# A change to a kernel

A Trainium2 kernel in raw Bass. Each change is traced through the code before it is run; then its result is given, and at the end why.

## The inputs

From the reference program:

~~~python
kernel_name = 'mk_xattn_seq_d4_seqx_r8_0d7540'
~~~

The reference program's inputs, by name, type and shape:

~~~text
x: float32 [8, 128, 128]
ctx_1024: float32 [8, 128, 128]
mask_BxS2_ff1: float32 [8, 128]
L0_xattn_wq: float32 [128, 128]
L0_xattn_wk: float32 [128, 128]
L0_xattn_wv: float32 [128, 128]
L0_xattn_wo: float32 [128, 128]
L0_xattn_bo: float32 [128]
L0_xattn_ln_gamma: float32 [128]
L0_xattn_ln_beta: float32 [128]
L1_xattn_wq: float32 [128, 1024]
L1_xattn_wk: float32 [128, 1024]
L1_xattn_wv: float32 [128, 1024]
L1_xattn_wo: float32 [1024, 128]
L1_xattn_norm_w: float32 [128]
L2_xattn_qkv_w: float32 [384, 128]
L2_xattn_sa_out_w: float32 [128, 128]
L2_xattn_sa_out_b: float32 [128]
L2_xattn_r_w1: float32 [128, 128]
L2_xattn_r_b1: float32 [128]
L2_xattn_r_w2: float32 [1, 128]
L2_xattn_r_b2: float32 [1]
L2_xattn_ca_in_w: float32 [384, 128]
L2_xattn_ca_in_b: float32 [384]
L2_xattn_ca_out_w: float32 [128, 128]
L2_xattn_ca_out_b: float32 [128]
L2_xattn_ff_w1: float32 [512, 128]
L2_xattn_ff_b1: float32 [512]
L2_xattn_ff_w2: float32 [128, 512]
L2_xattn_ff_b2: float32 [128]
L2_xattn_n1_g: float32 [128]
L2_xattn_n1_b: float32 [128]
L2_xattn_n2_g: float32 [128]
L2_xattn_n2_b: float32 [128]
L2_xattn_n3_g: float32 [128]
L2_xattn_n3_b: float32 [128]
L3_xattn_Wq: float32 [16, 128, 8]
L3_xattn_bq: float32 [16, 8]
L3_xattn_Wk: float32 [16, 128, 8]
L3_xattn_bk: float32 [16, 8]
L3_xattn_Wv: float32 [16, 128, 8]
L3_xattn_bv: float32 [16, 8]
L3_xattn_Wo: float32 [128, 128]
L3_xattn_bo: float32 [128]
L3_xattn_gamma: float32 [128]
L3_xattn_beta: float32 [128]
~~~

## The kernel

This version passes the check below. Parts that the changes do not touch are left out, as marked.

~~~python
from contextlib import ExitStack
import numpy as np
import concourse.bass as bass
from concourse import mybir
P = 128
B = 8
T = B * P
HALF = T // 2
PAIR = 2 * P
H = 16
E = 8
HD = 64
NT = H * HD // P
FF = 512
BLOCK = 64
G = 32
# ... lines 17 to 36 left out
N_MAT = _at
# ... lines 38 to 41 left out
def build(nc, xt_d, x_d, ctxt_d, mask_d, wmat_d, wcol_d, wrow_d, out_d):
    ctx = ExitStack()
    with ctx:
        def sb(name, shape, dt=F32):
            return ctx.enter_context(nc.sbuf_tensor(name, shape, dt))
        sems = {}
        def sem(name):
            if name not in sems:
                sems[name] = ctx.enter_context(nc.semaphore(name))
            return sems[name]
        wmat = sb("wmat", [P, N_MAT])
# ... lines 53 to 57 left out
        resid = sb("resid", [P, B, P])
        xn = sb("xn", [P, B, P])
        xnT = sb("xnT", [P, T])
        ctxT = sb("ctxT", [P, T])
        qT = sb("qT", [P, T])
        kT = sb("kT", [P, 2, T])
# ... lines 64 to 70 stand in the diff
        vpad = sb("vpad", [P, 2, 8, TWO])
        osum = sb("osum", [P, 2, PAIR])
        onorm = sb("onorm", [P, 2, P])
        onT = sb("onT", [P, 2, P])
        rsum = sb("rsum", [P, 2, H])
        maxs = sb("maxs", [P, 2, H])
        mres = sb("mres", [P, 2, 2, H])
# ... lines 78 to 80 left out
        stats = sb("stats", [P, B, 2])
        rstd = sb("rstd", [P, B])
# ... lines 83 to 95 left out
        identF = sb("identF", [P, P])
        identB = sb("identB", [P, P], BF16)
        causal = sb("causal", [P, 2, P], BF16)
        psum = ctx.enter_context(nc.psum_tensor("psum", [P, 8, 512], F32))
# ... lines 100 to 102 left out
        def bank(n, k=1):
            return psum[:, n, :] if k == 1 else psum[:, n:n + k, :].rearrange("p a n -> p (a n)")
        def mat(name):
            return wmat[:, MAT_AT[name][0]:MAT_AT[name][1]]
# ... lines 107 to 109 left out
        def row(name, n=1):
            i = ROWS.index(name)
            return wrow[:, i * P:(i + 1) * P].unsqueeze(1).broadcast_to([P, n, P])
        def tok(ap):
            return ap.rearrange("p (b t) -> p b t", t=P)
        def rg(j):
            return slice(G * j, G * j + G)
        def bt(b):
            return slice(b * P, b * P + P)
        class Layer:
# ... lines 120 to 129 left out
            def past(self, what, n):
                return sem(what), sum(self.PER[what][:self.at]) + n
        L0 = Layer("L0", 0, "0", E ** -0.5, vall, ctxT, ctxT)
        L2 = Layer("L2", 1, "2", P ** -0.5, vall, xnT, xnT)
# ... lines 134 to 161 left out
        FREED = {(0, 1): [(sem("kaug_out"), 1)],
                 (10, 1): [(sem("xnT_T2"), 2)], (11, 0): [L2.past("k_out", 2), L2.past("q_out", 2)],
                 (11, 1): [L2.past("v_out", 2)],
                 (13, 0): [LC.past("k_out", 1)], (13, 1): [LC.past("v_out", 1)],
                 (14, 0): [LC.past("k_out", 2)], (16, 0): [LC.past("v_out", 2)],
                 (17, 1): [L3.past("v_out", 1)], (18, 0): [L3.past("k_out", 1)],
                 (19, 1): [L3.past("v_out", 2)], (20, 0): [L3.past("k_out", 2)]}
        def freed(n, half, what, count):
            FREED.setdefault((n, half), []).append((what, count))
        for _n in range(B):
            if 2 <= _n <= 5:
# ... lines 173 to 178 stand in the diff
        freed(22, 1, sem("xnT_TF"), 1)
        freed(23, 0, sem("h_act"), 2)
        freed(23, 0, sem("h_dve"), 2)
        freed(23, 1, sem("ff_read"), 1)
        for _p in range(1, 4):
            freed(22 + 2 * _p, 0, sem("h_act"), 2 * _p + 2)
            freed(22 + 2 * _p, 0, sem("h_dve"), 2 * _p + 2)
            freed(22 + 2 * _p, 1, sem("ff_read"), _p + 1)
            if _p < 3:
                freed(23 + 2 * _p, 0, sem("xnT_T3"), _p + 1)
                freed(23 + 2 * _p, 1, *L3.past("q_out", _p + 1))
        freed(29, 0, sem("xnT_T3"), 4)
        freed(29, 1, *L3.past("q_out", 4))
        def S_ready(e, n, half):
# ... lines 193 to 195 left out
            if n == B:
                e.wait_ge(L1("exp_done"), 2 * B - 1 + half)
# ... lines 198 to 210 left out
                e.wait_ge(sem("exp_done"), 2 * n + half)
# ... lines 212 to 226 left out
        def pe_scores(e, n, half, m, mhalf):
# ... lines 228 to 257 left out
            if m is not None:
# ... lines 259 to 263 left out
                for i in range(4):
                    for a in range(2):
                        j = 2 * mhalf + a
                        mm = e.matmul(bank(4 + a)[:, bt(i)], sel[rg(j), i, :], mrow[rg(j), m % 2, :],
                                      start=False, stop=True, skip_group_check=True)
                mm.then_inc(sem("T_mm"), 1)
# ... lines 270 to 272 left out
        def pe_V(e, n):
            e.wait_ge(sem("exp_done"), 2 * n + 2)
            e.wait_ge(sem("vpad_in"), n + 1)
            if n >= 2:
                e.wait_ge(sem("z_read"), n - 1)
            if n == 0:
# ... lines 279 to 284 stand in the diff
                        pt = probs_of(n, half)[:, bt(2 * c + a)]
                        mm = e.matmul(o_bank(n)[rg(c), bt(half)], vpad[:, n % 2, 4 * half + c, G * a:G * a + G], pt,
                                      start=(a == 0), stop=(a == 1), skip_group_check=True)
            mm.then_inc(sem("V_mm"), 1)
        def pe_back(e, n):
            e.wait_ge(sem("osum"), n + 1)
            for half in range(2):
                mm = e.transpose(o_bank(n)[:, bt(2 + half)], osum[:, n % 2, bt(half)], identF[:, :])
            mm.then_inc(sem("back_mm"), 1)
        def pe_onT(e, n):
            e.wait_ge(sem("onorm"), n + 1)
            e.transpose(o_bank(n)[:, 0:P], onorm[:, n % 2, :], identF[:, :]).then_inc(sem("onT_mm"), 1)
        def pe_z(e, n):
            e.wait_ge(sem("onT"), n + 1)
            e.matmul(o_bank(n)[:, P:2 * P], onT[:, n % 2, :], mat(layer(n).o),
                     start=True, stop=True).then_inc(sem("z_mm"), 1)
        def pe_attn(e, steps, lo, hi, even, odd):
# ... lines 302 to 328 left out
             .then_inc(sem("exp_done"), 1)
        def act_osum(e, n):
            e.wait_ge(sem("V_mm"), n + 1)
            if n >= 2:
                e.wait_ge(sem("back_mm"), n - 1)
            e.copy(osum[:, n % 2, :], o_bank(n)[:, 0:PAIR]).then_inc(sem("osum"), 1)
        def act_onT(e, n):
            e.wait_ge(sem("onT_mm"), n + 1)
            if n >= 2:
                e.wait_ge(sem("z_mm"), n - 1)
            e.copy(onT[:, n % 2, :], o_bank(n)[:, 0:P]).then_inc(sem("onT"), 1)
        def act_attn(e, steps, lo, hi, even, odd):
            for s in steps:
                n1, n2, n3 = at(s - 1, lo, hi), at(s - 2, lo, hi), at(s - 3, lo, hi)
                if n3 is not None:
                    act_osum(e, n3)
                if n2 is not None:
                    act_exp(e, n2, 1)
                if n1 is not None:
                    act_mrow(e, n1)
                even(s)
                if n1 is not None:
                    act_exp(e, n1, 0)
                odd(s)
                if n3 is not None:
                    act_onT(e, n3)
# ... lines 355 to 379 left out
        def pool_attn(e, steps, lo, hi, extra):
            for s in steps:
                n, n1 = at(s, lo, hi), at(s - 1, lo, hi)
                if n1 is not None:
                    pool_v(e, n1)
                extra(s)
                if n is not None:
                    pool_split(e, n)
# ... lines 388 to 394 left out
        def dve_norm(e, n):
            o = o_bank(n)[:, PAIR:2 * PAIR].rearrange("p (h r) -> p h r", h=H)
            e.wait_ge(sem("back_mm"), n + 1)
            e.reciprocal(rsum[:, n % 2, :], o[:, :, ROW_SUM]).then_inc(sem("rsum"), 1)
            e.wait_ge(sem("rsum"), n + 1)
            if n >= 2:
                e.wait_ge(sem("onT_mm"), n - 1)
            e.tensor_tensor(onorm[:, n % 2, :].rearrange("p (h d) -> p h d", h=H), o[:, :, 0:E],
                            rsum[:, n % 2, :].unsqueeze(2).broadcast_to([P, H, E]), ALU.mult)\
             .then_inc(sem("onorm"), 1)
        def dve_z(e, n):
            L, b = layer(n), n % B
            e.wait_ge(sem("z_mm"), n + 1)
            e.wait_ge(sem(f"resid_{L.n}"), b // 4 + 1 if L in (L0, L2) else b // 2 + 1)
            e.tensor_tensor(x[:, b, :], o_bank(n)[:, P:2 * P], resid[:, b, :], ALU.add)\
             .then_inc(sem("z_read"), 1)
            dve_stats(e, L.n, b, sem("z_read"), n - b)
        def dve_stats(e, n, b, ready, past=0):
            e.wait_ge(ready, past + b + 1)
            e.bn_stats(stats6[:, b, :], x[:, b, :]).then_inc(sem(f"bn_{n}"), 1)
            e.wait_ge(sem(f"bn_{n}"), b + 1)
            e.bn_aggr(stats[:, b, :], stats6[:, b, :]).then_inc(sem(f"stats_{n}"), 1)
        def dve_attn(e, steps, lo, hi, even, odd):
            for s in steps:
                n, n3, n4 = at(s, lo, hi), at(s - 3, lo, hi), at(s - 4, lo, hi)
                if n is not None:
                    dve_max(e, n, 0)
                even(s)
                if n3 is not None:
                    dve_norm(e, n3)
                if n4 is not None:
                    dve_z(e, n4)
                if n is not None:
                    dve_max(e, n, 1)
                odd(s)
# ... lines 430 to 433 left out
        def pool_rstd(e, n, src, kind, eps, b0, nb):
            done = sem(f"rs_{n}")
            rs = rstd[:, b0:b0 + nb]
            count = 2 * (b0 // nb)
            e.wait_ge(sem(f"stats_{src}"), b0 + nb)
            if kind == "rms":
                e.wait_ge(sem(f"msq_{n}"), count + 2)
                var = meansq[:, b0:b0 + nb]
            else:
                var = stats[:, b0:b0 + nb, 1]
            e.tensor_scalar(rs, var, eps, None, ALU.add).then_inc(done, 1)
# ... lines 445 to 453 stand in the diff
        def dve_xn(e, n, kind, b0, nb):
            e.wait_ge(sem(f"rs_{n}"), 2 * (b0 // nb) + 2)
            for b in range(b0, b0 + nb):
                if kind == "rms":
                    e.tensor_scalar(xn[:, b, :], x[:, b, :], rstd[:, b:b + 1], None, ALU.mult)\
                     .then_inc(sem(f"xn_{n}"), 1)
                else:
                    e.tensor_scalar(xn[:, b, :], x[:, b, :], stats[:, b, 0:1], rstd[:, b:b + 1],
                                    ALU.subtract, ALU.mult).then_inc(sem(f"xn_{n}"), 1)
        def pe_turn(e, n, b0, nb, to, plain=False):
            if plain:
                e.wait_ge(sem("ff_read"), b0 // nb + 1)
            else:
                e.wait_ge(sem(f"xn_{n}"), b0 + nb)
            for b in range(nb):
                mm = e.transpose(bank(to)[:, bt(b)], (x if plain else xn)[:, b0 + b, :], identF[:, :])
            mm.then_inc(sem(f"turn_{n}"), 1)
        def act_turn(e, n, b0, nb, to, gain=None, bias=None):
            e.wait_ge(sem(f"turn_{n}"), b0 // nb + 1)
            e.activation(xnT[:, b0 * P:(b0 + nb) * P], bank(to)[:, 0:nb * P], ACT.Identity,
                         scale=col(gain) if gain else 1.0, bias=col(bias) if bias else 0.0)\
             .then_inc(sem(f"xnT_{n}"), 1)
        def pe_proj(e, L, name, b0, nb, to, c0=0):
            src = xnT if name == "q" else L.k_in
            for j in range(4):
                mm = e.matmul(bank(to)[rg(j), c0:c0 + nb * P], mat(L.q if name == "q" else L.k)[:, j::4],
                              src[:, b0 * P:(b0 + nb) * P], start=True, stop=True)
            mm.then_inc(sem(f"{name}_mm"), 1)
        def pe_v(e, L, g, to):
            for b in range(4):
                mm = e.matmul(bank(to)[:, bt(b)], L.v_in[:, bt(4 * g + b)], mat(L.v), start=True, stop=True)
            mm.then_inc(sem("v_mm"), 1)
        def act_proj(e, L, name, b0, nb, to, c0=0):
# ... lines 487 to 491 left out
        def act_v(e, L, g, to):
            e.wait_ge(*L.past("v_mm", g + 1))
            e.copy(L.vall[:, 4 * g:4 * g + 4, :], tok(bank(to))).then_inc(sem("v_out"), 1)
        def dve_v(e, L, g, to):
            e.wait_ge(*L.past("v_mm", g + 1))
            e.tensor_tensor(L.vall[:, 4 * g:4 * g + 4, :], tok(bank(to)), row(L.bv, 4), ALU.add)\
             .then_inc(sem("v_out"), 1)
        def dve_kept(e, name, g, src):
            out = qT if name == "q" else kT[:, L2.slot, :]
            e.tensor_tensor(
                out[:, g * HALF:(g + 1) * HALF].rearrange("p (b c t) -> p b c t", c=2, t=BLOCK),
                src.rearrange("p (b c t) -> p b c t", c=2, t=BLOCK),
                keep[:, :].unsqueeze(1).unsqueeze(3).broadcast_to([P, 4, 2, BLOCK]),
                ALU.mult).then_inc(sem(f"{name}_out"), 1)
        def send_rows(e, L, name, b0, nb, some=range(4)):
            e.wait_ge(*L.past(f"{name}_out", b0 // nb + 1))
            src = qT if name == "q" else kT[:, L.slot, :]
            to = qm if name == "q" else km[L.slot]
# ... lines 510 to 537 stand in the diff
            e.matmul(bank(to), ctxT[:, bt(c // 2)], mat("v1")[:, c % 2 * 512:(c % 2 + 1) * 512],
                     start=True, stop=True).then_inc(L1("v_mm"), 1)
# ... lines 540 to 579 stand in the diff
        def pe_out1(e, b, half):
# ... lines 581 to 642 stand in the diff
                e.wait_ge(L1("turn_mm"), 2 * b + half - 1)
            for s in range(8):
                ins = e.activation(probs[:, half, bt(s)], bank(2 * half, 2)[:, bt(s)],
                                   ACT.Exp, bias=maxs[:, b % 2, 8 * half + s:8 * half + s + 1])
            ins.then_inc(L1("exp_done"), 1)
        def act_pT1(e, b, half):
            e.wait_ge(L1("turn_mm"), 2 * b + half + 1)
            if b >= 1:
                e.wait_ge(L1("pv_mm"), 2 * b + half - 1)
# ... lines 652 to 704 stand in the diff
                e.wait_ge(sem("split_done"), B)
            e.tensor_reduce(maxs[:, b % 2, 8 * half:8 * half + 8],
                            bank(2 * half, 2).rearrange("p (h k) -> p h k", k=P), AX.X, ALU.max, negate=True)\
             .then_inc(L1("max_done"), 1)
        def dve_norm1(e, b, half):
# ... lines 710 to 713 left out
            e.wait_ge(L1("exp_done"), n)
            e.tensor_reduce(sums, p8, AX.X, ALU.add).then_inc(L1("sum"), 1)
            e.wait_ge(L1("sum"), n)
# ... lines 717 to 738 stand in the diff
                more(b, 1)
                if b + 1 < B:
                    dve_max1(e, b + 1, 1)
                more(b, 2)
        hT = mat("a1").rearrange("p (w c t) -> p w c t", w=2, c=4)
        def pe_f1(e, p):
            e.wait_ge(sem("xnT_TF"), p + 1)
            for c in range(4):
                mm = e.matmul(bank(c // 2)[:, c % 2 * PAIR:(c % 2 + 1) * PAIR], mat("f1")[:, bt(c)],
                              xnT[:, p * PAIR:(p + 1) * PAIR], start=True, stop=True)
                if c % 2:
                    mm.then_inc(sem("h_mm"), 1)
# ... lines 751 to 760 left out
        def pe_f2(e, p):
            e.wait_ge(sem("h_act"), 2 * p + 2)
            e.wait_ge(sem("h_dve"), 2 * p + 2)
            for b in range(2):
                for c in range(4):
                    mm = e.matmul(bank(2)[:, bt(b)], hT[:, p % 2, c, bt(b)], mat("f2")[:, bt(c)],
                                  start=(c == 0), stop=(c == 3))
            mm.then_inc(sem("f2_mm"), 1)
        def dve_ff(e, p):
            e.wait_ge(sem("f2_mm"), p + 1)
            e.wait_ge(sem("resid_FF"), p + 1)
            bs = slice(2 * p, 2 * p + 2)
            e.tensor_tensor(x[:, bs, :], tok(bank(2)[:, 0:PAIR]), resid[:, bs, :], ALU.add).then_inc(sem("ff_read"), 1)
        def free(e, s, odd):
            n = before(s + 1) if odd else before(s)
            e.wait_ge(sem("max_done"), 2 * n + 1 if odd else 2 * n + 2)
# ... lines 777 to 791 left out
            e.dma_start(wcol[:, :], wcol_d).then_inc(sem("in_cols"), 16)
            e.dma_start(x[:, :, :], x_d).then_inc(sem("in_x"), 16)
            e.dma_start(wrow[:, :], wrow_d.partition_broadcast(P)).then_inc(sem("in_rows"), 16)
            e.dma_start(wmat[:, c2:c3], wmat_d[:, c2:c3]).then_inc(sem("in_a1"), 16)
            e.dma_start(wmat[:, c3:N_MAT], wmat_d[:, c3:N_MAT]).then_inc(sem("in_w2"), 16)
# ... lines 797 to 821 left out
        def _(e):
# ... lines 823 to 827 left out
                            base=0, pattern=[[-1, P]], channel_multiplier=1).then_inc(sem("identF"), 1)
# ... lines 829 to 838 left out
            def extra0(s):
# ... lines 840 to 844 left out
                if s == 2:
                    e.wait_ge(sem("in_rows"), 16)
                    for g in range(2):
                        pool_resid(e, "L0", "bo_0", 4 * g, 4, "in_x", 16)
                if s in (3, 4, 5, 6):
# ... lines 850 to 868 stand in the diff
                    e.wait_ge(L1("s_mm"), 2 * B)
                    e.memset(km0[:, s - 8, :], 0.0).then_inc(sem("km0_zero"), 1)
                if 13 <= s <= 19 and s % 2:
                    pool_rstd(e, "TC", "L2", "ln", 1e-5, s - 13, 2)
# ... lines 873 to 886 left out
        def _(e):
            e.wait_ge(sem("identF"), 1)
# ... lines 889 to 905 left out
            for b in range(B):
                mm = e.transpose(kb[:, bt(b)], up[:, b, :], identB[:, :])
            mm.then_inc(sem("kaug_mm"), 1)
            e.wait_ge(sem("in_v1"), 16)
            e.wait_ge(*L0.past("v_out", 1))
            pe_v1(e, 0, v1_bank(0))
            e.wait_ge(*L0.past("k_out", 2))
            pe_v1(e, 1, v1_bank(1))
            e.wait_ge(*L0.past("q_out", 2))
            pe_v1(e, 2, v1_bank(2))
            e.wait_ge(*L0.past("v_out", 2))
# ... lines 917 to 919 left out
            def even0(s):
                if s == 1:
                    e.wait_ge(L1("v_out"), 3)
                    pe_v1(e, 6, v1_bank(6))
# ... lines 924 to 942 stand in the diff
                        e.wait_ge(L1("v_out"), c - 3)
                        pe_v1(e, c, v1_bank(c))
                if s == 1:
                    free(e, s, 1)
                    pe_v1(e, 7, v1_bank(7))
# ... lines 948 to 976 stand in the diff
                    pe_proj(e, L2, "k", 0, 4, 7)
                if (b, place) == (6, 0):
# ... lines 979 to 982 left out
                if (b, place) == (6, 1):
# ... lines 984 to 989 left out
                if (b, place) == (6, 4):
                    e.wait_ge(*L2.past("v_out", 1))
# ... lines 992 to 1025 left out
            def odd2(s):
# ... lines 1027 to 1040 left out
                if 14 <= s <= 20 and s % 2 == 0:
                    free(e, s, 1)
                    e.wait_ge(sem("xnT_TC"), (s - 14) // 2 + 1)
                    pe_proj(e, LC, "q", s - 14, 2, 0)
                if 22 <= s <= 28 and s % 2 == 0:
                    free(e, s, 1)
                    pe_f1(e, (s - 22) // 2)
                if 23 <= s <= 29 and s % 2:
# ... lines 1049 to 1055 stand in the diff
        @block.scalar
        def _(e):
            e.dma_start(mrows[:, :], mask_d.rearrange("(b t) -> b t", t=P)).then_inc(sem("in_mrows"), 16)
            e.dma_start(xnT[:, 0:HALF], xt_d[:, 0:HALF]).then_inc(sem("in_xT0"), 16)
            c0, c1, c2 = MAT_AT["v0"][0], MAT_AT["v1"][0], MAT_AT["a1"][0]
            e.dma_start(wmat[:, c0:c1], wmat_d[:, c0:c1]).then_inc(sem("in_v0"), 16)
            e.dma_start(wmat[:, c1:c2], wmat_d[:, c1:c2]).then_inc(sem("in_v1"), 16)
            e.dma_start(xnT[:, HALF:T], xt_d[:, HALF:T]).then_inc(sem("in_xT1"), 16)
# ... lines 1064 to 1067 left out
            act_proj(e, L0, "q", 4, 4, 6)
            act_v(e, L0, 1, 7)
            e.wait_ge(sem("kaug_mm"), 1)
            e.copy(kaug[:, :], bank(3).bitcast(BF16)).then_inc(sem("kaug_out"), 1)
            for c in range(4):
                act_v1(e, c, v1_bank(c))
            def even0(s):
                if s == 1:
# ... lines 1076 to 1089 stand in the diff
                    act_v1(e, 5, v1_bank(5))
                if s == 1:
# ... lines 1092 to 1111 stand in the diff
                    e.wait_ge(sem("r_mm"), 1)
                    e.activation(small[:, 6:8], bank(7)[:, 0:2], ACT.Relu, bias=col("r_b1"))\
                     .then_inc(sem("r_hidden"), 1)
                if (b, place) == (6, 2):
                    act_v(e, L2, 0, 7)
            act_l1(e, during1)
            e.wait_ge(sem("in_bias"), 64)
            def even2(s):
# ... lines 1120 to 1125 left out
                if 22 <= s <= 28 and s % 2 == 0:
                    if s > 22:
                        e.wait_ge(*L3.past("q_mm", (s - 22) // 2))
# ... lines 1129 to 1145 left out
        def _(e):
# ... lines 1147 to 1164 left out
            e.tensor_tensor(mu[:, 1, :], mu[:, 0, :], part[0][:, :, 0], ALU.subtract).then_inc(u, 1)
# ... lines 1166 to 1168 left out
            e.tensor_tensor(mu[:, 2, :], mu[:, 1, :], part[1][:, :, 0], ALU.subtract).then_inc(u, 1)
# ... lines 1170 to 1172 left out
            e.wait_ge(sem("identF"), 1)
            e.tensor_reduce(group[:, :], identF[:, :].rearrange("p (j c) -> p c j", c=G), AX.X, ALU.add)\
             .then_inc(c, 1)
            e.wait_ge(c, 1)
            e.tensor_reduce(pick[:, 0:1], group[:, 0:3], AX.X, ALU.add).then_inc(c, 1)
            e.tensor_reduce(pick[:, 4:8], group[:, 0:12].rearrange("p (k i) -> p i k", i=4), AX.X, ALU.add)\
             .then_inc(c, 1)
            e.wait_ge(c, 3)
# ... lines 1181 to 1210 stand in the diff
                    e.wait_ge(*L2.past("k_mm", 1))
                    r = sem("router")
                    e.tensor_copy(kept[:, 2, :], bank(7)).then_inc(r, 1)
                    e.wait_ge(r, 1)
                    e.tensor_reduce(small[:, 2:4], kept[:, 2, 0:P].rearrange("p (c t) -> p c t", c=2),
                                    AX.X, ALU.add).then_inc(r, 1)
                    e.wait_ge(r, 2)
                    e.tensor_scalar(small[:, 4:6], small[:, 2:4], 1.0 / BLOCK, None, ALU.mult).then_inc(r, 1)
                    e.tensor_copy(mat("v1")[:, 0:P], col("r_w2").broadcast_to([P, P])).then_inc(sem("r_hidden"), 1)
                if (b, place) == (6, 0):
                    e.wait_ge(sem("r_mm"), 2)
                    k = sem("keep")
                    e.tensor_scalar(keep[:, :], bank(7)[:, 0:2], col("r_b2"), 0.0, ALU.add, ALU.is_gt).then_inc(k, 1)
# ... lines 1224 to 1229 left out
                    e.tensor_scalar(keepr[:, 1, :], keepr[:, 0, :], -NEG, None, ALU.mult).then_inc(t, 1)
# ... lines 1231 to 1241 left out
                if (b, place) == (6, 2):
                    e.wait_ge(*L2.past("q_mm", 1))
                    dve_kept(e, "q", 0, bank(7))
                if (b, place) == (7, 1):
                    e.wait_ge(L1("exp_done"), 2 * B)
                    dve_max(e, B, 0)
                if (b, place) == (7, 2):
                    dve_max(e, B, 1)
# ... lines 1250 to 1256 stand in the diff
                    dve_v(e, L3, (s - 17) // 2, 2)
                if 23 <= s <= 29 and s % 2:
                    dve_ff(e, (s - 23) // 2)
            def output(b0):
                bs, n = slice(b0, b0 + 2), b0 // 2
                dve_xn(e, "N3", "ln", b0, 2)
                e.wait_ge(sem("xn_N3"), b0 + 2)
                e.tensor_tensor(xn[:, bs, :], xn[:, bs, :], row("g_3", 2), ALU.mult).then_inc(sem("aff3"), 1)
                e.wait_ge(sem("aff3"), n + 1)
                e.tensor_tensor(xn[:, bs, :], xn[:, bs, :], row("b_3", 2), ALU.add).then_inc(sem("out_ready"), 1)
            def odd2(s):
                if s == 9:
                    dve_xn(e, "T2", "ln", 4, 4)
                if s == 10:
                    for name, to in (("k", 0), ("q", 1)):
                        e.wait_ge(*L2.past(f"{name}_mm", 2))
# ... lines 1273 to 1347 left out
~~~

## The check

Each version is built for the chip and then run in the instruction-level simulator with its race detector on. The run must end, and the outputs must be finite and agree with the reference within bounds. A version can fail by a data race, a semaphore race, a deadlock, NaN or inf, wrong values, a read of memory that it has not written, or a refusal by the build. The simulator fills memory that was never written with NaN and refuses most reads of bytes that still belong to an earlier tile.

## Change 1, to the kernel above

~~~diff
--- before.py
+++ after.py
@@ -64,7 +64,7 @@
         qm = sb("qm", [P, 4, T])
         km0 = sb("km0", [P, 4, T])
         km1 = sb("km1", [P, 4, T])
-        u_even = sb("u_even", [P, H, PAIR])
+        qk_even = sb("qk_even", [P, 2, NT, PAIR])
         v1all = sb("v1all", [P, B, H * HD])
         probs = sb("probs", [P, 4, T])
         vall = sb("vall", [P, B, P])
@@ -173,6 +173,10 @@
                 freed(_n, 1, sem("v_out_L1"), 2 * _n + 5)
             if 2 <= _n <= 6:
                 freed(_n, 0, sem("v_out_L1"), 2 * _n + 4)
+        freed(6, 1, sem("a_out"), 1)
+        freed(7, 0, sem("a_out"), 2)
+        freed(7, 0, sem("xnT_T1"), 1)
+        freed(7, 1, sem("a_out"), 3)
         for _p in range(4):
             freed(14 + 2 * _p, 1, sem("xnT_TC"), _p + 1)
             freed(15 + 2 * _p, 0, *LC.past("q_out", _p + 1))
@@ -279,6 +283,8 @@
                 e.wait_ge(*L0.past("q_out", 2))
             if n == 1:
                 e.wait_ge(*L0.past("v_out", 2))
+            if n == B:
+                e.wait_ge(L1("z_read"), B)
             for half in range(2):
                 for a in range(2):
                     for c in range(4):
@@ -445,9 +451,9 @@
             e.wait_ge(done, count + 1)
             e.tensor_tensor(rs, rs, small[:, 0:1].broadcast_to([P, nb]), ALU.pow).then_inc(done, 1)
         def dve_msq(e, n, src, g):
-            bs = slice(4 * g, 4 * g + 4)
+            bs = slice(2 * g, 2 * g + 2)
             m = sem(f"msq_{n}")
-            e.wait_ge(sem(f"stats_{src}"), 4 * g + 4)
+            e.wait_ge(sem(f"stats_{src}"), 2 * g + 2)
             e.tensor_tensor(meansq[:, bs], stats[:, bs, 0], stats[:, bs, 0], ALU.mult).then_inc(m, 1)
             e.wait_ge(m, 2 * g + 1)
             e.tensor_tensor(meansq[:, bs], meansq[:, bs], stats[:, bs, 1], ALU.add).then_inc(m, 1)
@@ -510,28 +516,21 @@
             cols = slice(b0 * P, (b0 + nb) * P)
             for i in some:
                 e.dma_start(to[i::4, i, cols], src[i::4, cols]).then_inc(sem(f"{name}m{b0 // 4 if name == 'k' else b0 // 2}"), 16)
-        u_of = (u_even, km0[:, :, :].rearrange("p i (c k) -> p (i c) k", k=PAIR))
+        qk_of = (qk_even, km0[:, :, :].rearrange("p (a i) (c k) -> p a (i c) k", a=2, k=PAIR))
+        KIND = {"q": 0, "k": 1}
         v1 = v1all
         pT = probs[:, 2:4, :]
-        on1 = [resid[:, 2 * t:2 * t + 2, :] for t in range(4)] + \
-              [tok(wmat[:, t * 2 * P:(t + 1) * 2 * P]) for t in range(2)] + \
-              [xn[:, 4 + 2 * t:6 + 2 * t, :] for t in range(2)]
-        z1 = onorm[:, :, :].rearrange("p a q -> p (a q)")
+        on1 = (resid, kT[:, 0, :].rearrange("p (t q) -> p t q", q=P))
         a1 = mat("a1").rearrange("p (h n) -> p h n", n=P)
         kept = mat("a1").rearrange("p (w n) -> p w n", n=HALF)
         L1 = lambda what: sem(f"{what}_L1")
-        def pe_a1(e, g):
-            for t in range(4):
-                for h in range(2):
-                    r = slice(HD * h, HD * h + HD)
-                    k = 2 * (4 * g + t)
-                    mm = e.matmul(bank(2 * g + h)[:, bt(t)], a1[r, k + 1, :], a1[r, k, :],
-                                  start=True, stop=True)
+        def pe_a1(e, g, to):
+            for k in range(4):
+                mm = e.transpose(bank(to)[:, bt(k)], a1[:, 4 * g + k, :], identF[:, :])
             mm.then_inc(sem("a_mm"), 1)
-        def act_a1(e, g):
+        def act_a1(e, g, to):
             e.wait_ge(sem("a_mm"), g + 1)
-            e.copy(a1[:, 8 * g:8 * g + 8, :].rearrange("p (t h) n -> p h t n", h=2),
-                   psum[:, 2 * g:2 * g + 2, :].rearrange("p h (t n) -> p h t n", n=P)).then_inc(sem("a_out"), 1)
+            e.copy(a1[:, 4 * g:4 * g + 4, :], tok(bank(to))).then_inc(sem("a_out"), 1)
         def v1_bank(c):
             return 4 + c % 4 if c < 4 else {4: 4, 5: 5, 6: 6, 7: 0}.get(c, 0 if c % 2 else 2)
         def pe_v1(e, c, to):
@@ -540,40 +539,51 @@
         def act_v1(e, c, to):
             e.wait_ge(L1("v_mm"), c + 1)
             e.copy(v1[:, c // 2, c % 2 * 512:(c % 2 + 1) * 512], bank(to)).then_inc(L1("v_out"), 1)
-        def pe_u1(e, i, g):
-            done = i * NT + g
-            if (i, g) == (1, 4):
-                e.wait_ge(sem("xnT_T1"), 2)
+        def chunk_at(i, name, c):
+            return 8 * i + 4 * (c // 2) + 2 * (name == "q") + c % 2
+        def chunk_bank(i, name, c):
+            return 7 if i else chunk_at(i, name, c) % 4
+        def pe_chunk(e, i, name, c):
+            n = chunk_at(i, name, c)
             if i:
-                e.wait_ge(L1("u_out"), done)
-            for h in range(2):
-                mm = e.matmul(bank(7 if i else g % 4)[:, 2 * h * P:2 * (h + 1) * P], a1[:, 2 * g + h, :],
-                              ctxT[:, 2 * i * P:2 * (i + 1) * P], start=True, stop=True)
-            mm.then_inc(L1("u_mm"), 1)
-        def act_u1(e, i, g):
-            e.wait_ge(L1("u_mm"), i * NT + g + 1)
-            e.copy(u_of[i % 2][:, 2 * g:2 * g + 2, :], bank(7 if i else g % 4).rearrange("p (h k) -> p h k", h=2))\
-             .then_inc(L1("u_out"), 1)
+                e.wait_ge(L1("c_out"), n)
+            if name == "q" and c == 0:
+                e.wait_ge(sem("xnT_T1"), i + 1)
+            if name == "k" and (i, c) in ((1, 2), (2, 0)):
+                e.wait_ge(sem("xnT_T1"), i + 2)
+            src = xnT if name == "q" else ctxT
+            for t in range(2):
+                mm = e.matmul(bank(chunk_bank(i, name, c))[:, t * PAIR:(t + 1) * PAIR],
+                              a1[:, 2 * (2 * c + t) + KIND[name], :], src[:, i * PAIR:(i + 1) * PAIR],
+                              start=True, stop=True)
+            mm.then_inc(L1("c_mm"), 1)
+        def act_chunk(e, i, name, c):
+            e.wait_ge(L1("c_mm"), chunk_at(i, name, c) + 1)
+            e.copy(qk_of[i % 2][:, KIND[name], 2 * c:2 * c + 2, :],
+                   bank(chunk_bank(i, name, c)).rearrange("p (t k) -> p t k", t=2)).then_inc(L1("c_out"), 1)
         def chunks(b):
             if b // 2 + 1 >= B // 2:
                 return [(), (), (), ()]
-            return [(4 * (b % 2) + n,) for n in range(4)]
+            c = 2 * (b % 2)
+            return [("k", c), ("k", c + 1), ("q", c), ("q", c + 1)]
         def pe_s1(e, b, half):
             i, bb = b // 2, b % 2
-            e.wait_ge(L1("u_out"), i * NT + 4 * half + 4 if b else NT)
+            e.wait_ge(L1("c_out"), chunk_at(i, "q", 2 * half + 1) + 1 if b else 6 + 2 * half)
             if b >= 1:
                 e.wait_ge(L1("exp_done"), 2 * b + half - 1)
-            for g in range(2):
-                h0 = 8 * half + 4 * g
-                mm = e.matmul(bank(2 * half + g), xnT[:, bt(b)], u_of[i % 2][:, h0:h0 + 4, bt(bb)],
-                              start=True, stop=True)
+            qk = qk_of[i % 2]
+            for t in range(4):
+                for pp in range(2):
+                    r = slice(HD * pp, HD * pp + HD)
+                    mm = e.matmul(bank(2 * half + pp)[:, bt(t)], qk[r, 0, 4 * half + t, bt(bb)],
+                                  qk[r, 1, 4 * half + t, bt(bb)], start=True, stop=True)
             mm.then_inc(L1("s_mm"), 1)
         def pe_turn1(e, b, half):
             e.wait_ge(L1("norm"), 2 * b + half + 1)
             if 2 * b + half >= 1:
                 e.wait_ge(L1("pT_out"), 2 * b + half)
             else:
-                e.wait_ge(sem("exp_done"), 2 * B)
+                e.wait_ge(sem("xnT_T1"), 2)
             for s in range(8):
                 mm = e.transpose(bank(4, 2)[:, bt(s)], probs[:, half, bt(s)], identF[:, :])
             mm.then_inc(L1("turn_mm"), 1)
@@ -581,62 +591,55 @@
             e.wait_ge(L1("pT_out"), 2 * b + half + 1)
             if 2 * b + half >= 1:
                 e.wait_ge(L1("o_out"), 2 * b + half)
-            if b >= 2 and b % 2 == 0 and half == 0:
-                e.wait_ge(L1("z_read"), b // 2)
-            for s in range(8):
-                t, pp, h = s // 2, s % 2, 8 * half + s
-                mm = e.matmul(bank(6)[HD * pp:HD * pp + HD, bt(t)],
-                              v1[:, b, h * HD:(h + 1) * HD], pT[:, half, bt(s)],
-                              start=True, stop=True)
+            if half == 0:
+                if b:
+                    e.wait_ge(L1("z_read"), b)
+                else:
+                    e.wait_ge(sem("z_read"), B)
+            for t in range(4):
+                for pp in range(2):
+                    h = 8 * half + 2 * t + pp
+                    mm = e.matmul(bank(6)[HD * pp:HD * pp + HD, bt(t)],
+                                  v1[:, b, h * HD:(h + 1) * HD], pT[:, half, bt(4 * pp + t)],
+                                  start=True, stop=True)
             mm.then_inc(L1("pv_mm"), 1)
-        def z1_bank(i):
-            return bank(7 if i == B // 2 - 1 else 6)
-        def pe_z1(e, i, tiles=range(NT)):
-            e.wait_ge(L1("o_out"), 4 * (i + 1) - (tiles[-1] < NT - 1))
-            for t in tiles:
-                mm = e.matmul(z1_bank(i)[:, 0:2 * P], mat("o1")[:, bt(t)], on1[t],
+        def pe_z1(e, b):
+            e.wait_ge(L1("o_out"), 2 * b + 2)
+            for t in range(NT):
+                mm = e.matmul(bank(6)[:, 0:P], on1[b % 2][:, t, :], mat("o1")[:, bt(t)],
                               start=(t == 0), stop=(t == NT - 1))
-            if tiles[-1] == NT - 1:
-                mm.then_inc(L1("z_mm"), 1)
-        def pe_zturn1(e, i):
-            e.wait_ge(L1("z_out"), i + 1)
-            for bb in range(2):
-                mm = e.transpose(z1_bank(i)[:, bt(2 + bb)], z1[:, bt(bb)], identF[:, :])
-            mm.then_inc(L1("zt_mm"), 1)
+            mm.then_inc(L1("z_mm"), 1)
         def pe_l1(e, more):
-            pe_s1(e, 0, 0)
-            pe_s1(e, 0, 1)
             for b in range(B):
                 c = chunks(b)
+                i = b // 2 + 1
                 if b + 1 < B:
                     pe_s1(e, b + 1, 0)
-                if b >= 2 and b % 2 == 0:
-                    pe_z1(e, b // 2 - 1)
-                for g in c[0]:
-                    pe_u1(e, b // 2 + 1, g)
+                if b == 0:
+                    pe_z(e, B - 1)
+                else:
+                    pe_z1(e, b - 1)
+                if c[0]:
+                    if b == 0:
+                        e.wait_ge(sem("z_read"), B)
+                    pe_chunk(e, i, *c[0])
                 more(b, 0)
-                if b >= 2 and b % 2 == 0:
-                    pe_zturn1(e, b // 2 - 1)
                 pe_turn1(e, b, 0)
-                for g in c[1]:
-                    pe_u1(e, b // 2 + 1, g)
+                if c[1]:
+                    pe_chunk(e, i, *c[1])
                 more(b, 1)
                 pe_out1(e, b, 0)
-                for g in c[2]:
-                    pe_u1(e, b // 2 + 1, g)
+                if c[2]:
+                    pe_chunk(e, i, *c[2])
                 more(b, 2)
                 pe_turn1(e, b, 1)
-                for g in c[3]:
-                    pe_u1(e, b // 2 + 1, g)
+                if c[3]:
+                    pe_chunk(e, i, *c[3])
                 more(b, 3)
                 if b + 1 < B:
                     pe_s1(e, b + 1, 1)
-                if b == B - 1:
-                    e.wait_ge(*L2.past("q_out", 1))
-                    pe_z1(e, B // 2 - 1, range(0, NT // 2))
                 pe_out1(e, b, 1)
                 more(b, 4)
-            pe_z1(e, B // 2 - 1, range(NT // 2, NT))
         def act_exp1(e, b, half):
             e.wait_ge(L1("max_done"), 2 * b + half + 1)
             if b >= 1:
@@ -652,53 +655,33 @@
             e.copy(pT[:, half, :], bank(4, 2)).then_inc(L1("pT_out"), 1)
         def act_out1(e, b, half):
             e.wait_ge(L1("pv_mm"), 2 * b + half + 1)
-            if b >= 2 and b % 2 == 0:
-                e.wait_ge(L1("z_mm"), b // 2)
-            if b == 0 and half:
-                e.wait_ge(sem("turn_T1"), 2)
-            src = bank(6).rearrange("p (t q) -> p t q", q=P)
-            bb = b % 2
-            if half == 0:
-                to = resid[:, :, :].rearrange("p (t c) q -> p t c q", c=2)[:, :, bb, :]
-                e.copy(to, src).then_inc(L1("o_out"), 1)
-            else:
-                to = tok(wmat[:, 0:4 * P]).rearrange("p (t c) q -> p t c q", c=2)[:, :, bb, :]
-                e.copy(to, src[:, 0:2, :])
-                to = xn[:, 4:8, :].rearrange("p (t c) q -> p t c q", c=2)[:, :, bb, :]
-                e.copy(to, src[:, 2:4, :]).then_inc(L1("o_out"), 1)
-        def act_z1(e, i):
-            e.wait_ge(L1("z_mm"), i + 1)
-            if i >= 1:
-                e.wait_ge(L1("zt_mm"), i)
-            e.copy(z1, z1_bank(i)[:, 0:2 * P]).then_inc(L1("z_out"), 1)
+            if b >= 2:
+                e.wait_ge(L1("z_mm"), b - 1)
+            e.copy(on1[b % 2][:, 4 * half:4 * half + 4, :], tok(bank(6))).then_inc(L1("o_out"), 1)
         def act_l1(e, more):
-            act_exp1(e, 0, 0)
-            act_exp1(e, 0, 1)
             for b in range(B):
                 c = chunks(b)
-                if b >= 2 and b % 2 == 0:
-                    act_z1(e, b // 2 - 1)
-                for g in c[0]:
-                    act_u1(e, b // 2 + 1, g)
+                i = b // 2 + 1
+                if c[0]:
+                    act_chunk(e, i, *c[0])
                 more(b, 0)
                 act_pT1(e, b, 0)
-                for g in c[1]:
-                    act_u1(e, b // 2 + 1, g)
+                if c[1]:
+                    act_chunk(e, i, *c[1])
                 more(b, 1)
                 if b + 1 < B:
                     act_exp1(e, b + 1, 0)
-                for g in c[2]:
-                    act_u1(e, b // 2 + 1, g)
+                if c[2]:
+                    act_chunk(e, i, *c[2])
                 act_out1(e, b, 0)
                 more(b, 2)
                 act_pT1(e, b, 1)
-                for g in c[3]:
-                    act_u1(e, b // 2 + 1, g)
+                if c[3]:
+                    act_chunk(e, i, *c[3])
                 more(b, 3)
                 act_out1(e, b, 1)
                 if b + 1 < B:
                     act_exp1(e, b + 1, 1)
-            act_z1(e, B // 2 - 1)
         def dve_max1(e, b, half):
             e.wait_ge(L1("s_mm"), 2 * b + half + 1)
             if b == 0 and half == 0:
@@ -717,22 +700,18 @@
             e.reciprocal(rec, sums).then_inc(L1("rec"), 1)
             e.wait_ge(L1("rec"), n)
             e.tensor_tensor(p8, p8, rec.unsqueeze(2).broadcast_to([P, 8, P]), ALU.mult).then_inc(L1("norm"), 1)
-        def dve_z1(e, i):
-            e.wait_ge(L1("zt_mm"), i + 1)
-            xs = x[:, 2 * i:2 * i + 2, :]
-            e.tensor_tensor(xs, tok(z1_bank(i)[:, 2 * P:4 * P]), xs, ALU.add).then_inc(L1("z_read"), 1)
-            for b in (2 * i, 2 * i + 1):
-                dve_stats(e, "L1", b, L1("z_read"), i - b)
+        def dve_z1(e, b):
+            e.wait_ge(L1("z_mm"), b + 1)
+            e.tensor_tensor(x[:, b, :], bank(6)[:, 0:P], x[:, b, :], ALU.add).then_inc(L1("z_read"), 1)
+            dve_stats(e, "L1", b, L1("z_read"))
         def dve_l1(e, more):
-            dve_max1(e, 0, 0)
-            dve_max1(e, 0, 1)
             dve_norm1(e, 0, 0)
             for b in range(B):
                 if b + 1 < B:
                     dve_max1(e, b + 1, 0)
                 dve_norm1(e, b, 1)
-                if b >= 2 and b % 2 == 0:
-                    dve_z1(e, b // 2 - 1)
+                if b:
+                    dve_z1(e, b - 1)
                 more(b, 0)
                 if b + 1 < B:
                     dve_norm1(e, b + 1, 0)
@@ -850,19 +829,17 @@
                     e.memset(km1[:, s - 3, :], 0.0)
                 if s == 7:
                     e.memset(keepr[:, :, :], 0.0).then_inc(sem("km1_zero"), 1)
-                if s == 8:
-                    pool_rstd(e, "N0", "L0", "ln", 1e-5, 0, 4)
-                if s == 10:
-                    pool_rstd(e, "T1", "X1", "rms", 1e-6, 0, 4)
-            pool_attn(e, range(0, 11), 0, B, extra0)
-            pool_rstd(e, "N0", "L0", "ln", 1e-5, 4, 4)
-            pool_rstd(e, "T1", "X1", "rms", 1e-6, 4, 4)
+                if 5 <= s <= 11 and s % 2:
+                    pool_rstd(e, "N0", "L0", "ln", 1e-5, s - 5, 2)
+                if 6 <= s <= 12 and s % 2 == 0:
+                    pool_rstd(e, "T1", "X1", "rms", 1e-6, s - 6, 2)
+            pool_attn(e, range(0, 13), 0, B, extra0)
             pool_rstd(e, "T2", "L1", "ln", 1e-5, 0, 4)
             def extra2(s):
                 if s == 9:
                     pool_rstd(e, "T2", "L1", "ln", 1e-5, 4, 4)
                 if s == 10:
-                    e.wait_ge(L1("z_mm"), B // 2)
+                    e.wait_ge(L1("z_mm"), B)
                     for g in range(2):
                         pool_resid(e, "L2", "bo_2", 4 * g, 4, "stats_L1", 4 * g + 4)
                 if s in (8, 9, 10, 11):
@@ -924,19 +901,20 @@
                 if 2 <= s <= 5:
                     free(e, s, 0)
                     pe_v1(e, 2 * s + 4, v1_bank(2 * s + 4))
+                if s in (6, 7):
+                    if s == 6:
+                        e.wait_ge(sem("in_a1"), 16)
+                    free(e, s, 0)
+                    pe_a1(e, 2 * (s - 6), 2)
                 if s == 8:
                     free(e, 7, 1)
-                    e.wait_ge(L1("v_out"), 2 * B)
-                    e.wait_ge(sem("in_a1"), 16)
-                    pe_a1(e, 0)
+                    e.wait_ge(sem("a_out"), 4)
+                    pe_chunk(e, 0, "k", 0)
+                    pe_chunk(e, 0, "k", 1)
                 if s == 9:
-                    e.wait_ge(sem("a_out"), 2)
-                    pe_u1(e, 0, 0)
-                    pe_u1(e, 0, 1)
-                if s == 10:
-                    e.wait_ge(L1("u_out"), 2)
-                    pe_u1(e, 0, 4)
-                    pe_u1(e, 0, 5)
+                    e.wait_ge(L1("c_out"), 2)
+                    pe_chunk(e, 0, "k", 2)
+                    pe_chunk(e, 0, "k", 3)
             def odd0(s):
                 if s == 0:
                     for c in (4, 5):
@@ -948,29 +926,35 @@
                 if 2 <= s <= 5:
                     free(e, s, 1)
                     pe_v1(e, 2 * s + 5, v1_bank(2 * s + 5))
+                if s in (6, 7):
+                    free(e, s, 1)
+                    pe_a1(e, 2 * (s - 6) + 1, 0)
+                if s == 6:
+                    pe_turn(e, "T1", 0, 2, 1)
                 if s == 8:
                     free(e, 8, 0)
                     e.wait_ge(sem("mT_read"), B)
-                    pe_a1(e, 1)
+                    pe_chunk(e, 0, "q", 0)
+                    pe_chunk(e, 0, "q", 1)
                 if s == 9:
-                    pe_u1(e, 0, 2)
-                    pe_u1(e, 0, 3)
-                if s == 10:
-                    e.wait_ge(L1("u_out"), 4)
-                    pe_u1(e, 0, 6)
-                    pe_u1(e, 0, 7)
-            pe_attn(e, range(0, 12), 0, B, even0, odd0)
+                    e.wait_ge(L1("c_out"), 4)
+                    pe_chunk(e, 0, "q", 2)
+                    pe_chunk(e, 0, "q", 3)
+            pe_attn(e, range(0, 10), 0, B, even0, odd0)
+            e.wait_ge(sem("in_w2"), 16)
+            pe_s1(e, 0, 0)
+            pe_back(e, B - 1)
+            pe_z(e, B - 2)
             e.wait_ge(sem("exp_done"), 2 * B)
-            pe_turn(e, "T1", 0, 4, 4)
-            e.wait_ge(sem("z_read"), B)
-            e.wait_ge(sem("xnT_T1"), 1)
-            e.wait_ge(sem("in_w2"), 16)
+            pe_turn(e, "T1", 2, 2, 4)
+            pe_s1(e, 0, 1)
+            pe_onT(e, B - 1)
             def during1(b, place):
-                if (b, place) == (0, 3):
-                    e.wait_ge(L1("u_out"), NT + 4)
-                    pe_turn(e, "T1", 4, 4, 7)
+                if (b, place) in ((0, 3), (1, 3)):
+                    e.wait_ge(L1("c_out"), 12 + 4 * b)
+                    pe_turn(e, "T1", 4 + 2 * b, 2, 7)
                 if (b, place) == (5, 3):
-                    e.wait_ge(L1("u_out"), NT * B // 2)
+                    e.wait_ge(L1("c_out"), 4 * B)
                     pe_turn(e, "T2", 0, 4, 7)
                 if (b, place) == (5, 4):
                     e.wait_ge(sem("xnT_T2"), 1)
@@ -1049,7 +1033,7 @@
                     free(e, s, 1)
                     pe_turn(e, "T3", s - 23, 2, 0, plain=True)
             pe_scores(e, B + 1, 0, None, 0)
-            pe_zturn1(e, B // 2 - 1)
+            pe_z1(e, B - 1)
             pe_mT(e, B)
             pe_scores(e, B + 1, 1, B, 0)
             pe_attn(e, range(10, 37), B, N_ITEM, even2, odd2)
@@ -1076,14 +1060,14 @@
                     act_v1(e, 6, v1_bank(6))
                 if 2 <= s <= 5:
                     act_v1(e, 2 * s + 4, v1_bank(2 * s + 4))
+                if s in (6, 7):
+                    act_a1(e, 2 * (s - 6), 2)
                 if s == 8:
-                    act_a1(e, 0)
+                    act_chunk(e, 0, "k", 0)
+                    act_chunk(e, 0, "k", 1)
                 if s == 9:
-                    act_u1(e, 0, 0)
-                    act_u1(e, 0, 1)
-                if s == 10:
-                    act_u1(e, 0, 4)
-                    act_u1(e, 0, 5)
+                    act_chunk(e, 0, "k", 2)
+                    act_chunk(e, 0, "k", 3)
             def odd0(s):
                 if s == 0:
                     act_v1(e, 4, v1_bank(4))
@@ -1092,20 +1076,26 @@
                     act_v1(e, 7, v1_bank(7))
                 if 2 <= s <= 5:
                     act_v1(e, 2 * s + 5, v1_bank(2 * s + 5))
+                if s in (6, 7):
+                    act_a1(e, 2 * (s - 6) + 1, 0)
+                if s == 6:
+                    e.wait_ge(sem("in_cols"), 16)
+                    act_turn(e, "T1", 0, 2, 1, "norm_w")
                 if s == 8:
-                    act_a1(e, 1)
+                    act_chunk(e, 0, "q", 0)
+                    act_chunk(e, 0, "q", 1)
                 if s == 9:
-                    act_u1(e, 0, 2)
-                    act_u1(e, 0, 3)
-                if s == 10:
-                    act_u1(e, 0, 6)
-                    act_u1(e, 0, 7)
-            act_attn(e, range(0, 12), 0, B, even0, odd0)
-            e.wait_ge(sem("in_cols"), 16)
-            act_turn(e, "T1", 0, 4, 4, "norm_w")
+                    act_chunk(e, 0, "q", 2)
+                    act_chunk(e, 0, "q", 3)
+            act_attn(e, range(0, 10), 0, B, even0, odd0)
+            act_osum(e, B - 1)
+            act_exp1(e, 0, 0)
+            act_turn(e, "T1", 2, 2, 4, "norm_w")
+            act_onT(e, B - 1)
+            act_exp1(e, 0, 1)
             def during1(b, place):
-                if (b, place) == (0, 3):
-                    act_turn(e, "T1", 4, 4, 7, "norm_w")
+                if (b, place) in ((0, 3), (1, 3)):
+                    act_turn(e, "T1", 4 + 2 * b, 2, 7, "norm_w")
                 if (b, place) == (5, 3):
                     act_turn(e, "T2", 0, 4, 7, "n1_g", "n1_b")
                 if (b, place) == (6, 0):
@@ -1181,30 +1171,39 @@
             e.tensor_copy(ones3[:, :], pick[:, 0:1].broadcast_to([P, HALF])).then_inc(sem("sel"), 1)
             e.tensor_copy(sel[:, :, :], pick[:, 4:8].unsqueeze(2).broadcast_to([P, 4, P])).then_inc(sem("sel"), 1)
             masked_k(1, 5)
-            def norm0(g):
-                bs = slice(4 * g, 4 * g + 4)
-                dve_xn(e, "N0", "ln", 4 * g, 4)
-                e.wait_ge(sem("xn_N0"), 4 * g + 4)
-                e.tensor_tensor(xn[:, bs, :], xn[:, bs, :], row("g_0", 4), ALU.mult).then_inc(sem("aff"), 1)
-                e.wait_ge(sem("aff"), 2 * g + 1)
-                e.tensor_tensor(x[:, bs, :], xn[:, bs, :], row("b_0", 4), ALU.add).then_inc(sem("aff"), 1)
-            def input1(g):
-                for b in range(4 * g, 4 * g + 4):
-                    dve_stats(e, "X1", b, sem("aff"), 2 * g + 1 - b)
-                dve_msq(e, "T1", "X1", g)
+            def norm0(p):
+                e.wait_ge(sem("rs_N0"), 2 * p + 2)
+                for b in (2 * p, 2 * p + 1):
+                    e.scalar_tensor_tensor(out=xn[:, b, :], in0=x[:, b, :], scalar=stats[:, b, 0:1],
+                                           in1=row("g_0")[:, 0, :], op0=ALU.subtract, op1=ALU.mult)\
+                     .then_inc(sem("scaled"), 1)
+                for b in (2 * p, 2 * p + 1):
+                    e.wait_ge(sem("scaled"), b + 1)
+                    e.scalar_tensor_tensor(out=x[:, b, :], in0=xn[:, b, :], scalar=rstd[:, b:b + 1],
+                                           in1=row("b_0")[:, 0, :], op0=ALU.mult, op1=ALU.add)\
+                     .then_inc(sem("shifted"), 1)
+                for b in (2 * p, 2 * p + 1):
+                    dve_stats(e, "X1", b, sem("shifted"))
+                dve_msq(e, "T1", "X1", p)
             def even0(s):
-                if s == 9:
-                    norm0(0)
-                if s == 10:
-                    input1(0)
-                if s == 11:
-                    dve_xn(e, "T1", "rms", 0, 4)
-            dve_attn(e, range(0, 12), 0, B, even0, lambda s: None)
-            norm0(1)
+                if s in (6, 8):
+                    dve_xn(e, "T1", "rms", s - 6, 2)
+            def odd0(s):
+                if s in (5, 7, 9):
+                    norm0((s - 5) // 2)
+            dve_attn(e, range(0, 10), 0, B, even0, odd0)
+            dve_max1(e, 0, 0)
+            dve_norm(e, B - 1)
+            dve_z(e, B - 2)
+            dve_max1(e, 0, 1)
+            dve_xn(e, "T1", "rms", 4, 2)
             def during1(b, place):
                 if (b, place) == (0, 0):
-                    input1(1)
-                    dve_xn(e, "T1", "rms", 4, 4)
+                    dve_z(e, B - 1)
+                if (b, place) == (0, 1):
+                    norm0(3)
+                if (b, place) == (1, 0):
+                    dve_xn(e, "T1", "rms", 6, 2)
                 if (b, place) == (4, 2):
                     dve_xn(e, "T2", "ln", 0, 4)
                 if (b, place) == (5, 2):
@@ -1250,7 +1249,7 @@
             dve_l1(e, during1)
             def even2(s):
                 if s == 9:
-                    dve_z1(e, B // 2 - 1)
+                    dve_z1(e, B - 1)
                 if s == 13:
                     dve_v(e, LC, 0, 2)
                 if s in (17, 19):
~~~

### Trace

1. Hunks in order.
 - `u_even` becomes `qk_even` [P,2,8,256], still 4096 fp32 per partition.
 - New `freed` entries for scores (6,1), (7,0), (7,1). `pe_V` gains a wait on `z_read_L1` ≥ 8 at n == B.
 - `dve_msq` works on pairs.
 - `pe_a1`/`act_a1` transpose weights through banks 2 and 0.
 - `pe_chunk`/`act_chunk` replace `u1` (banks 0-3, then 7). `pe_s1` contracts 64 rows.
 - `pe_out1`, `pe_z1`, `act_out1`, `dve_z1` go per block through bank 6, with `on1` = resid and kT slot 0.
 - Pool steps run to 12, while PE, ACT and DVE stop at 9 with hand-placed tails.
 - T1 turns come in pairs. `norm0` is fused under `scaled` and `shifted`.

2. Values. The old product `a1[r,k+1].T @ a1[r,k]` was applied to ctxT over index k+1, so k is the query weight and k+1 the key weight. `KIND = {"q": 0, "k": 1}` agrees. `a1[:, 2*(2c+t)+KIND]`, transposed, is [model, head pair], and its product with xnT or ctxT is [head pair, token]. `pe_s1` puts head 8half+2t+pp in bank 2half+pp, column block t, which is softmax slot 4pp+t. `pe_out1` reads `bt(4 * pp + t)` with that h. Output tile 4half+t matches `on1[b % 2][:, 4 * half:4 * half + 4, :]`. In `pe_z1`, `on1.T @ o1` gives [q, n] directly, so the old turn is not needed.

3. Views. km0 is [P,4,1024]. `(a i) (c k)` with a=2, k=256 gives i=2, c=4, and the i step of 1024 equals 4·256, so (i c) is uniform: [P,2,8,256].

4. Weight transposes. At s=6 even, `free(e, 6, 0)` then g=0 into bank 2; scores (6,1) wait `a_out` 1. At s=6 odd, g=1 goes to bank 0 and the T1 turn to bank 1; scores (7,0) wait `a_out` 2 and `xnT_T1` 1. At s=7 even, g=2 goes to bank 2, released at (7,1) by `a_out` 3. At s=7 odd, g=3 goes to bank 0, and s=8 waits `a_out` 4. Could the transpose of `pe_mT` live in bank 1? The tail order `pe_scores(B+1, 0)`, `pe_mT(B)`, `pe_scores(B+1, 1)` leaves banks 0 and 1 occupied at that time, which points to bank 2 or 3, and `mT_read` is waited before chunks enter those. The body of `pe_mT` is left out.

5. First chunks. `chunk_at` orders k0,k1,q0,q1,k2,k3,q2,q3 as 0..7, the emission order. Chunks 0,1 use banks 0,1; 2,3 use banks 2,3 after max_done 16; 4,5 wait `c_out` 2; 6,7 wait 4. `pe_s1(0,0)` needs banks 0,1 drained, count 6; half 1 needs 8. The condition gives `6 + 2 * half`.

6. Later chunks. Chunk 8 enters bank 7, where item 7 of layer 0 still lives; `e.wait_ge(sem("z_read"), B)` precedes it. The turn at (0,3) waits `c_out` 12; chunk 12, k at (1,2), waits `xnT_T1` 3. The turn at (1,3) waits 16; chunk 16, (2,0), waits 4. q at c=0 wants i+1 turns: 2, 3, 4, each issued earlier. The last chunk is index 31, and the T2 turn waits 32. Score b=2 half 0 needs 12 (all from b=0), half 1 needs 16. Pair 2 overwrites qk_even at b=2: its `c_mm` follows `pe_s1(1,1)`, and the Trainium skill's tensor engine page says matmuls complete in program order. Closed.

7. Row tiles. Rows 0-63 and 64-127 could overlap in time; the PSUM page makes two row tiles in one bank × quadrant a collision. Here pp selects both the rows and bank 2half+pp, so the overlapping pair uses different banks. Each start=True group is one matmul, so cleared bits lose no partial sum.

8. Bank 6 cycle. b=0 half 0 waits layer 0's `z_read` 8, which also orders ACT's write of resid behind `dve_z(7)`. For b ≥ 1, half 0 waits `z_read_L1` b. Half 1 waits `o_out` 2b+1; `pe_z1(b)` waits 2b+2. `act_out1` at b=2 waits `z_mm` 1, at b=7 waits 6: exactly the previous reader of that `on1` slot. `pe_z1(7)` writes bank 6, V(8) waits for 8 reads. Pool's layer 2 resid waits `z_mm` 8. kT slot 0 has its layer 0 rows sent and consumed before any layer 1 output, since V of item 7 lies behind them.

9. Shortened attention. ACT at s=9 has done exp(7,1), osum(6), onT(6); the tail adds 7. DVE has done norm(6), z(5); the tail adds norm(7), z(6), and `during1` z(7). PE's tail adds back(7), z(6), onT(7), and z(7) inside `pe_l1`. Is V(7) inside step 9? The `pe_attn` body is left out, so this cannot be closed; `act_osum` opening step n+3 is compatible with V ending step n+2.

10. Tail deadlock. PE: s1(0,0), back(7) waits osum(7), which ACT issues first. ACT exp1(0,0) waits DVE max1(0,0), which needs s1(0,0) and split 8 (pool s=7). PE's turn(2,2) needs xn 4, from DVE even 8. s1(0,1) needs `c_out` 8; onT(7) needs norm(7), after back(7). In b=0, s1(1,0) needs exp 1, z(7) needs onT(7), then z_read 8. DVE reaches z(7) after norm1(0,0), max1(1,0), norm1(0,1), all of which have producers ahead. No cycle.

11. Banks 4 and 5. The turn waits `exp_done` 16; `pe_turn1(0,0)` waits `xnT_T1` 2, so ACT has read bank 4. Exp1(0,0) overwrites probs after `act_osum(7)` waited `V_mm` 8.

12. Norm chain. Pool s=5 waits stats_L0 2, from z(1) at DVE s=5; split(5) follows it and is not needed by z(1). norm0(0) at odd 5 waits rs_N0 2. Stats X1 give 2, msq_T1 gives 2, pool s=6 gives rs_T1 2, DVE even 6 consumes it. Last trip: z(7), pool s=11, norm0(3) at (0,1) waits 8, pool s=12, xn(6,2) at (1,0), turn at (1,3) waits xn 8. `dve_msq` g=3 waits 7 and Pool wants 8: consistent. Pool rewrites rstd for T1 only after stats X1, hence after `shifted` read it. (x−mean)·g then ·rstd+b is the same normalisation.

13. Legality and early reads. `scalar_tensor_tensor` takes SBUF tensors with [P,1] fp32 scalars, all from partition 0, so no quadrant mismatch. Rows g_0/b_0 follow `in_rows` through `resid_L0`. `norm_w` has `in_cols` waited at s=6. a1 has `in_a1`; `in_w2` precedes the first `pe_z`-style use of o1. The writer of `small[:, 0:1]`, now read at s=5, is left out.

14. Weighing. Every printed handoff has a matching count, and no certain fault appears. The riskiest new access is bank 7's first chunk and bank 6's first product while layer 0 drains; `e.wait_ge(sem("z_read"), B)` closes both. Remaining doubt lies in the unseen `pe_attn` body and unseen early constants. The forecast is a pass.

Verdict before the run: it passes the check (chance of passing: 82 in 100).

### Result

The version passed the check. It also gave the right result on a Trainium2 chip.

## Why change 1 passed

A near version deadlocked:

~~~text
DeadlockException: Deadlock detected!
simulate(): machine quiescent with 21 timeline(s) still parked — deadlock:
  core 0 I-1578: parked on SemWait { wait: SyncWait { sync_type: semaphore, id: 196, ant_name: Some("c_out_L1"), wait_mode: sem_ge_imm, wait_value: Some(14), wait_reg: None }, receive_overhead_ns: 12 }
  core 0 I-368: parked on SemWait { wait: SyncWait { sync_type: semaphore, id: 155, ant_name: Some("stats_L1"), wait_mode: sem_ge_imm, wait_value: Some(4), wait_reg: None }, receive_overhead_ns: 35 }
[cut]
~~~

From that version to this one (the hunks that bear on the fault; 5 others are left out):

~~~diff
--- before.py
+++ after.py
@@ -541,5 +541,7 @@
             e.copy(v1[:, c // 2, c % 2 * 512:(c % 2 + 1) * 512], bank(to)).then_inc(L1("v_out"), 1)
         def chunk_at(i, name, c):
-            return 8 * i + 4 * (name == "q") + c
+            return 8 * i + 4 * (c // 2) + 2 * (name == "q") + c % 2
+        def chunk_bank(i, name, c):
+            return 7 if i else chunk_at(i, name, c) % 4
         def pe_chunk(e, i, name, c):
             n = chunk_at(i, name, c)
@@ -559,12 +561,13 @@
             e.wait_ge(L1("c_mm"), chunk_at(i, name, c) + 1)
             e.copy(qk_of[i % 2][:, KIND[name], 2 * c:2 * c + 2, :],
-                   bank(7 if i else c).rearrange("p (t k) -> p t k", t=2)).then_inc(L1("c_out"), 1)
+                   bank(chunk_bank(i, name, c)).rearrange("p (t k) -> p t k", t=2)).then_inc(L1("c_out"), 1)
         def chunks(b):
             if b // 2 + 1 >= B // 2:
                 return [(), (), (), ()]
-            return [(("k", "q")[b % 2], n) for n in range(4)]
+            c = 2 * (b % 2)
+            return [("k", c), ("k", c + 1), ("q", c), ("q", c + 1)]
         def pe_s1(e, b, half):
             i, bb = b // 2, b % 2
-            e.wait_ge(L1("c_out"), chunk_at(i, "q", 2 * half + 1) + 1)
+            e.wait_ge(L1("c_out"), chunk_at(i, "q", 2 * half + 1) + 1 if b else 6 + 2 * half)
             if b >= 1:
                 e.wait_ge(L1("exp_done"), 2 * b + half - 1)
~~~

The fragile place is `pe_s1(e, b + 1, 0)` at the head of each trip of `pe_l1`. It waits on `c_out_L1` before PE issues that trip's chunks, so every chunk it counts must belong to an earlier trip. At b=1 it is `pe_s1(2, 0)`, with i=1. The count is `chunk_at(1, "q", 1) + 1` = 8+0+2+1+1 = 12, and indices 8 to 11 are exactly the four of trip 0: `return [("k", c), ("k", c + 1), ("q", c), ("q", c + 1)]`. Half 1 needs 16 and stands after trip 1's chunks 12 to 15.

In the near version `8 * i + 4 * (name == "q") + c` makes the same wait 8+4+1+1 = 14, while `(("k", "q")[b % 2], n)` gives trip 0 only the k chunks. By trip 1 only 12 chunks have been issued, and the q chunks stand behind the wait on the same PE stream. The message parks I-1578 on `c_out_L1` at 14, likely this wait. The `stats_L1` wait at 4 is likely Pool's T2 rstd, starved behind it.

The rule comes from the code: a wait must not need increments caused by work later on its own in-order stream. The new order matches need, since scores of half 0 use only c = 0 and 1 of both kinds.

The trace in hindsight. The forecast was right. Step 6 decided it: "Score b=2 half 0 needs 12 (all from b=0), half 1 needs 16" is the count that the near version broke. Step 14 nevertheless ranked the bank 7 and bank 6 handoffs as riskiest. Step 4 placed the transpose of `pe_mT` in bank 2 or 3 by inference, with its body left out. Step 9 left V(7) open, with the body of `pe_attn` left out, and step 13 left open the writer of `small[:, 0:1]`. The pass shows that none of the three hid a fault in the simulator, and the right chip result agrees. It does not show which bank the transpose of `pe_mT` uses.

To carry over. When work is split into chunks counted by one semaphore, compute for each consumer the count it waits for and the number already issued ahead of it on the same stream. Do this for the first consumer of a new group, where the order of the chunks decides whether that count can be reached.
